# A change to a kernel

A Trainium2 kernel in raw Bass. Each change is traced through the code before it is run; then its result is given, and at the end why.

## The inputs

From the reference program:

~~~python
kernel_name = 'mk_macaron_d2_jaxref_r4_8c5c6d'
~~~

The reference program's inputs, by name, type and shape:

~~~text
L0_attn_x: float32 [8, 512, 256]
L0_attn_wq: float32 [256, 256]
L0_attn_wk: float32 [256, 256]
L0_attn_wv: float32 [256, 256]
L0_attn_in_proj_w: float32 [768, 256]
L0_attn_in_proj_b: float32 [768]
L0_attn_out_w: float32 [256, 256]
L0_attn_out_b: float32 [256]
L0_ffn_Wg: float32 [256, 8]
L0_ffn_W1: float32 [8, 256, 1024]
L0_ffn_b1: float32 [8, 1024]
L0_ffn_W2: float32 [8, 1024, 256]
L0_ffn_b2: float32 [8, 256]
L1_attn_w_q: float32 [16, 256, 64]
L1_attn_w_k: float32 [16, 256, 64]
L1_attn_w_v: float32 [16, 256, 64]
L1_attn_w_o: float32 [1024, 256]
L1_ffn_gate_w: float32 [16, 256]
L1_ffn_w1: float32 [16, 256, 128]
L1_ffn_w2: float32 [16, 128, 256]
L1_ffn_w3: float32 [16, 256, 128]
L1_ffn_ws1: float32 [256, 256]
L1_ffn_ws2: float32 [256, 256]
L1_ffn_ws3: float32 [256, 256]
~~~

## The kernel

This version passes the check below. Parts that the changes do not touch are left out, as marked.

~~~python
import concourse.bass as bass
from concourse import mybir
from contextlib import ExitStack
import numpy as np
F32 = mybir.dt.float32
F32R = mybir.dt.float32r
BF16 = mybir.dt.bfloat16
I32 = mybir.dt.int32
ALU = mybir.AluOpType
ACT = mybir.ActivationFunctionType
AX = mybir.AxisListType
ds = bass.ds
P = 128
TOK, D = 4096, 256
NT = TOK // P
KC = D // P
GT = 4
GTOK = GT * P
NG = NT // GT
BATCH, SEQ = 8, 512
EPS = 1e-5
E0, CAP, FF = 8, 1024, 1024
# ... lines 23 to 29 stand in the diff
    def __init__(self, eng, sem):
        self.eng, self.sem, self.base, self.n = eng, sem, 0, 0
    def mark(self, ins):
        ins.then_inc(self.sem, 1)
        self.n += 1
    def link(self, ins):
        self.mark(ins)
        self.wait()
    def wait(self):
        self.eng.wait_ge(self.sem, self.base + self.n)
    def enter(self, base):
        self.base, self.n = base, 0
def mm3(pe, out, a_hi, a_lo, b_hi, b_lo, start, stop):
    pe.matmul(out, a_hi, b_hi, start=start, stop=False, skip_group_check=True)
    pe.matmul(out, a_hi, b_lo, start=False, stop=False, skip_group_check=True)
    return pe.matmul(out, a_lo, b_hi, start=False, stop=stop, skip_group_check=True)
def row_stats(dve, st, arrived, xs, stats, mean, var, rstd, tmp, half):
    for t in range(stats.shape[1]):
        if t % GT == 0:
            arrived(t // GT)
        last = dve.bn_stats(stats[:, t], xs[:, t])
    st.link(last)
    me, mo = stats[:, :, 1], stats[:, :, 4]
    st.mark(dve.tensor_tensor(mean[:], me, mo, ALU.add))
    st.mark(dve.tensor_tensor(tmp[:], me, mo, ALU.subtract))
    st.link(dve.tensor_tensor(var[:], stats[:, :, 2], stats[:, :, 5], ALU.add))
    st.link(dve.tensor_tensor(tmp[:], tmp[:], tmp[:], ALU.mult))
    st.mark(dve.tensor_scalar(mean[:], mean[:], 0.5, None, ALU.mult))
    st.mark(dve.tensor_scalar(tmp[:], tmp[:], 0.25, EPS, ALU.mult, ALU.add))
    st.wait()
    st.link(dve.scalar_tensor_tensor(var[:], var[:], 1.0 / D, tmp[:], ALU.mult, ALU.add))
    st.link(dve.tensor_scalar(half[:], var[:].bitcast(I32), 1, None, ALU.logical_shift_right))
    st.link(dve.tensor_scalar(rstd[:].bitcast(I32), half[:], -1.0, float(0x5F3759DF), ALU.mult, ALU.add))
    for _ in range(4):
        st.link(dve.tensor_tensor(tmp[:], rstd[:], rstd[:], ALU.mult))
        st.link(dve.tensor_tensor(tmp[:], tmp[:], var[:], ALU.mult))
        st.link(dve.tensor_scalar(tmp[:], tmp[:], -0.5, 1.5, ALU.mult, ALU.add))
        st.link(dve.tensor_tensor(rstd[:], rstd[:], tmp[:], ALU.mult))
class Pools:
# ... lines 69 to 73 left out
    def sb(self, name, shape, dt=F32):
        words = int(np.prod(shape[1:]))
        if words > self.SMALL or dt not in (F32, I32) or shape[0] != P:
            return self.ctx.enter_context(self.nc.sbuf_tensor(f"{self.tag}_{name}", shape, dt))
        if self.at + words > self.PACK:
            self.pack = self.ctx.enter_context(self.nc.sbuf_tensor(f"{self.tag}_small{self.packs}", [P, self.PACK], F32))
            self.packs, self.at = self.packs + 1, 0
        part = self.pack[:, self.at:self.at + words]
        self.at += words
        if dt != F32:
            part = part.bitcast(dt)
        dims = "abcd"[:len(shape) - 1]
        if len(dims) > 1:
            part = part.rearrange(f"p ({' '.join(dims)}) -> p {' '.join(dims)}", **dict(zip(dims, shape[1:])))
        return part
    def ps(self, name, shape, dt=F32):
        return self.ctx.enter_context(self.nc.psum_tensor(f"{self.tag}_{name}", shape, dt))
    def sem(self, name):
        return self.nc.alloc_semaphore(name=f"{self.tag}_{name}")
def ffn0_route(nc, tag, x_in, x_out, rows, wg, const, idx):
    with ExitStack() as ctx:
# ... lines 95 to 101 stand in the diff
        half = sb("half", [P, NT], I32)
        wg_sb = sb("wg", [P, KC, E0])
        logit = sb("logit", [P, E0, NT])
        gate = sb("gate", [P, NT, E0])
# ... lines 106 to 126 stand in the diff
        lt = ps("lt", [P, 512])
# ... lines 128 to 136 stand in the diff
        xv = x_in.rearrange("(t p) d -> p t d", p=P)
        ov = x_out.rearrange("(t p) d -> p t d", p=P)
        rv = rows.rearrange("(t p) d -> p t d", p=P)
        ident = const[:, C_ID:C_ID + P]
# ... lines 141 to 146 stand in the diff
                sp.dma_start(xs[:, g * GT:(g + 1) * GT], xv[:, g * GT:(g + 1) * GT]).then_inc(loaded[g], 16)
                if g == 0:
                    sp.dma_start(wg_sb[:], wg.rearrange("(k p) e -> p k e", p=P)).then_inc(c_loaded, 16)
            for g in range(NG):
                sp.wait_ge(loaded[g], 16)
                sp.dma_start(ov[:, g * GT:(g + 1) * GT], xs[:, g * GT:(g + 1) * GT]).then_inc(stored, 16)
            sp.wait_ge(gate_ready, 1)
            sp.dma_start(rv[:, :, D:ROW], gate[:]).then_inc(stored, 16)
            sp.wait_ge(stored, 16 * (NG + 1))
        @block.gpsimd
# ... lines 157 to 165 stand in the diff
                act.wait_ge(tp_ready, g + 1)
                if g >= 2:
                    act.wait_ge(lg_ready, g - 1)
                for k in range(KC):
                    last = act.activation(xT[:, g % 2, k], tp[:, g % 2, k], ACT.Copy)
                last.then_inc(xt_ready, 1)
            act.wait_ge(dve_for_pe, 1)
# ... lines 173 to 178 stand in the diff
                pe.wait_ge(xn_ready, g + 1)
                if g >= 2:
# ... lines 181 to 187 stand in the diff
                for t in range(GT):
                    for k in range(KC):
                        last = pe.matmul(lg[:, g * GT + t], xT[:, g % 2, k, t * P:(t + 1) * P], wg_sb[:, k],
                                         start=(k == 0), stop=(k == KC - 1), skip_group_check=True)
                last.then_inc(lg_ready, 1)
            pe.wait_ge(c_loaded, 16)
            transposes(0)
            for g in range(NG):
                if g + 1 < NG:
                    transposes(g + 1)
                logits(g)
            pe.wait_ge(dve_for_pe, 1)
            for h in range(2):
                last = pe.transpose(lt[:, h * P:(h + 1) * P], logit[:].rearrange("p e (s h) -> p h (e s)", h=2)[:, h], ident)
            last.then_inc(pe_done, 1)
            pe.wait_ge(dve_for_pe, 2)
            pe.transpose(sm[0:1, 0:P], top[:, 0:1], ident).then_inc(pe_done, 1)
# ... lines 205 to 213 stand in the diff
            pe.wait_ge(dve_for_pe, 5)
            for h in range(2):
# ... lines 216 to 240 stand in the diff
            dve.tensor_copy(logit[:], lg[:].rearrange("p t e -> p e t")).then_inc(dve_for_pe, 1)
            dve.wait_ge(pe_done, 1)
            st.link(dve.tensor_copy(lk[:], lt[:, 0:2 * P]))
            dve.tensor_reduce(top[:, 0:1], lk[:], AX.X, ALU.max, apply_absolute_value=True).then_inc(dve_for_pe, 1)
            dve.wait_ge(pe_done, 2)
            st.link(dve.tensor_reduce(top[0:1, 2:3], sm[0:1, 0:P], AX.X, ALU.max))
# ... lines 247 to 266 stand in the diff
            st.link(dve.tensor_tensor(tie[:], ge[:], over[:], ALU.subtract))
            st.mark(dve.tensor_tensor_scan(pre_over[:], over[:], over[:], 0.0, ALU.add, ALU.bypass))
            st.link(dve.tensor_tensor_scan(pre_tie[:], tie[:], tie[:], 0.0, ALU.add, ALU.bypass))
            dve.tensor_copy(tot2[:, 0:1], pre_over[:, 2 * P - 1:2 * P])
            dve.tensor_copy(tot2[:, 1:2], pre_tie[:, 2 * P - 1:2 * P]).then_inc(dve_for_pe, 1)
            dve.wait_ge(pe_done, 4)
            st.link(dve.tensor_copy(offs[:], sm[:, 0:4]))
            st.link(dve.tensor_tensor(off_tie[:], offs[:, 1:2], offs[:, 2:3], ALU.add))
            st.mark(dve.scalar_tensor_tensor(pre_over[:], pre_over[:], offs[:, 0:1], over[:], ALU.add, ALU.mult))
            st.link(dve.scalar_tensor_tensor(pre_tie[:], pre_tie[:], off_tie[:], tie[:], ALU.add, ALU.mult))
            dve.tensor_tensor(place[:], pre_over[:], pre_tie[:], ALU.add).then_inc(dve_for_pe, 1)
            dve.wait_ge(pe_done, 5)
            flat = lambda a: a[:].rearrange("p h e s -> p (h e s)")
            st.link(dve.tensor_scalar(flat(slot_i), lt[:, 0:2 * P], -1.0, None, ALU.add))
# ... lines 281 to 287 stand in the diff
            st.link(dve.tensor_tensor(hot_c[:], flat(col_f).unsqueeze(2).to_broadcast([P, n_col, CC]),
                                      iota8[:].unsqueeze(1).to_broadcast([P, n_col, CC]), ALU.is_equal))
            st.mark(dve.tensor_scalar(ids[:, :, 0:CC], hot_c[:], const[:, C_PART:C_PART + 1], None, ALU.mult))
            for h in range(2):
                tiles = const[:, C_TILE:C_TILE + NT].rearrange("p (s h) -> p h s", h=2)[:, h]
                hv = lambda a: a.rearrange("p (h e s) c -> p h e s c", h=2, e=E0)[:, h]
                for e in range(E0):
# ... lines 295 to 308 stand in the diff
def ffn0_experts(nc, tag, rows, x_out, w1, b1, w2, b2, const, idx):
    with ExitStack() as ctx:
        pool = Pools(nc, ctx, tag)
        sb, ps, sem = pool.sb, pool.ps, pool.sem
        HALF = CAP // GTOK
        N = HALF * FC
        WCOL = KC * FF + FC * D
        WP = WCOL // N
        raw = sb("raw", [P, 2, WCOL])
        w_hi, w_lo = sb("w_hi", [P, 2, WCOL], F32R), sb("w_lo", [P, 2, WCOL], F32R)
        b1_sb = sb("b1", [P, 2, FC])
        b2_sb = sb("b2", [P, 2, D])
        xg = sb("xg", [P, CC, ROW])
        gates = sb("gates", [P, 2, CC])
        x_hi, x_lo = sb("x_hi", [P, KC, CAP], F32R), sb("x_lo", [P, KC, CAP], F32R)
        hid = sb("hid", [P, 2, GTOK])
        h_hi, h_lo = sb("h_hi", [P, 2, GTOK], F32R), sb("h_lo", [P, 2, GTOK], F32R)
        y = sb("y", [P, HALF, GT, D])
        h_ps = ps("h_ps", [P, 2, 512])
        t_ps = ps("t_ps", [P, 2, 512])
        o_ps = ps("o_ps", [P, HALF, GT, D])
# ... lines 330 to 340 left out
        ident = const[:, C_ID:C_ID + P]
# ... lines 342 to 349 left out
        def _(sp):
            def weights(e, b):
# ... lines 352 to 354 left out
                sp.dma_start(b2_sb[:, b], b2v[e].to_broadcast([P, D])).then_inc(b2_in[b], 16)
# ... lines 356 to 361 left out
            for e in range(2, E0):
                following(e, e % 2)
        @block.gpsimd
        def _(gp):
            def gather(e):
                for c in range(CC):
                    gp.indirect_dma_start(out=xg[:, c], out_offset=None, in_=rows,
                                          in_offset=bass.IndirectOffsetOnAxis(ap=idx[:, e, c:c + 1], axis=0)).then_inc(gathered, 16)
            def body(e, more):
# ... lines 371 to 374 left out
                for c in range(CC):
# ... lines 376 to 379 left out
                    gp.indirect_dma_start(out=x_out, out_offset=bass.IndirectOffsetOnAxis(ap=idx[:, e, c:c + 1], axis=0),
                                          in_=y[:, c // GT, c % GT], in_offset=None, compute_op=ALU.add).then_inc(added, 16)
            gather(0)
            for e in range(E0):
                body(e, e + 1 < E0)
            gp.wait_ge(added, E0 * 16 * CC)
        @block.tensor
        def _(pe):
            def transposes(e):
                pe.wait_ge(gathered, (e + 1) * (16 * CC))
                for j in range(CC // 2):
                    if j >= 2:
                        pe.wait_ge(x_lo_done, e * (CC // 2) + (j - 1))
                    for c in range(2):
                        for k in range(KC):
                            last = pe.transpose(t_ps[:, j % 2, (k * 2 + c) * P:(k * 2 + c + 1) * P],
                                                xg[:, 2 * j + c, k * P:(k + 1) * P], ident)
# ... lines 397 to 429 left out
            with pe.Fori(0, E0 // 2 - 1) as i:
                body(i * 2 + 1, 1, True)
                body(i * 2 + 2, 0, True)
            body(E0 - 1, 1, False)
        @block.scalar
        def _(act):
# ... lines 436 to 447 left out
            def body(e, b, more):
                act.wait_ge(b1_in[b], (e // 2 + 1) * 16 if isinstance(e, int) else loads_of(e, b))
                for n in range(N):
# ... lines 451 to 454 left out
                    act.activation(hid[:, n % 2], h_ps[:, n % 2], ACT.Gelu, bias=b1_sb[:, b, f:f + 1]).then_inc(hid_ready, 1)
# ... lines 456 to 466 left out
            def scale_y(e, b, g):
# ... lines 468 to 470 left out
                for t in range(GT):
                    last = act.activation(y[:, g, t], y[:, g, t], ACT.Copy, scale=gates[:, b, g * GT + t:g * GT + t + 1])
# ... lines 473 to 477 left out
            with act.Fori(0, E0 // 2 - 1) as i:
                body(i * 2 + 1, 1, True)
                body(i * 2 + 2, 0, True)
            body(E0 - 1, 1, False)
        @block.vector
        def _(dve):
# ... lines 484 to 495 left out
            def xg_gate(e, b):
                return xg[:, :, D + e] if isinstance(e, int) else xg[:, :, ds(e + D, 1)].rearrange("p c o -> p (c o)")
            def add_b2(e, b, g):
# ... lines 499 to 503 left out
                dve.tensor_tensor(y[:, g], o_ps[:, g], b2_sb[:, b].unsqueeze(1).to_broadcast([P, GT, D]),
                                  ALU.add).then_inc(y_sum, 1)
# ... lines 506 to 520 left out
            with dve.Fori(0, E0 // 2 - 1) as i:
                body(i * 2 + 1, 1, True)
                body(i * 2 + 2, 0, True)
            body(E0 - 1, 1, False)
# ... lines 525 to 528 left out
def moe(nc, tag, x_in, x_out, gate_w, w1, w3, w2, const):
    with ExitStack() as ctx:
        pool = Pools(nc, ctx, tag)
        sb, ps, sem = pool.sb, pool.ps, pool.sem
        xs = sb("xs", [P, NT, D])
        x_hi, x_lo = sb("x_hi", [P, KC, TOK], F32R), sb("x_lo", [P, KC, TOK], F32R)
        xn = sb("xn", [P, 2, GT, D])
        stats = sb("stats", [P, NT, 6])
        mean, var, rstd, tmp = (sb(n, [P, NT]) for n in ("mean", "var", "rstd", "tmp"))
        half = sb("half", [P, NT], I32)
        gw, gw_hi, gw_lo = sb("gw", [P, KC, E1]), sb("gw_hi", [P, KC, E1], F32R), sb("gw_lo", [P, KC, E1], F32R)
        coef = sb("coef", [P, NT, UNITS])
        sc = sb("sc", [P, NT, E1])
        q = sb("q", [P, NT, E1])
        q2 = sb("q2", [P, NT, E1])
        best = sb("best", [P, NT, 8])
        r1, r2 = sb("r1", [P, NT]), sb("r2", [P, NT])
        g1, g2 = sb("g1", [P, NT, EG]), sb("g2", [P, NT, EG])
# ... lines 547 to 554 left out
        xn_ready, t_ready, x_hi_done, x_lo_done = (sem(n) for n in ("xn_ready", "t_ready", "x_hi_done", "x_lo_done"))
# ... lines 556 to 561 left out
        ident = const[:, C_ID:C_ID + P]
        block = ctx.enter_context(nc.Block())
        t_ps = [h1_ps, h3_ps]
        lg_ps = o_ps[:].rearrange("p b t d -> p (b t d)")[:, 0:NT * E1].rearrange("p (t e) -> p t e", e=E1)
# ... lines 566 to 573 left out
        def _(sp):
            def weights(u, b):
                for n, w in enumerate((w1, w3)):
# ... lines 577 to 579 left out
            sp.dma_start(xs[:, 0:GT], xv[:, 0:GT]).then_inc(loaded[0], 16)
# ... lines 581 to 583 left out
            for g in range(1, NG):
                sp.dma_start(xs[:, g * GT:(g + 1) * GT], xv[:, g * GT:(g + 1) * GT]).then_inc(loaded[g], 16)
# ... lines 586 to 588 left out
            for g in range(NG):
                sp.wait_ge(o_used, (UNITS - 1) * NG + g + 1)
                sp.dma_start(ov[:, g * GT:(g + 1) * GT], xs[:, g * GT:(g + 1) * GT]).then_inc(stored, 16)
            sp.wait_ge(stored, 16 * NG)
        @block.tensor
        def _(pe):
            def transposes(g):
                pe.wait_ge(xn_ready, g + 1)
                if g >= 2:
                    pe.wait_ge(x_lo_done, g - 1)
                for t in range(GT):
                    for k in range(KC):
                        last = pe.transpose(t_ps[k][:, g % 2, t * P:(t + 1) * P], xn[:, g % 2, t, k * P:(k + 1) * P], ident)
# ... lines 602 to 648 left out
            with pe.Fori(1, UNITS // 2) as i:
# ... lines 650 to 653 left out
        def _(act):
# ... lines 655 to 688 left out
            with act.Fori(0, UNITS // 2 - 1) as i:
# ... lines 690 to 693 left out
        def _(dve):
# ... lines 695 to 697 left out
            row_stats(dve, st, lambda g: dve.wait_ge(loaded[g], 16), xs, stats, mean, var, rstd, tmp, half)
# ... lines 699 to 701 left out
            def normalise(g):
                if g >= 2:
                    dve.wait_ge(t_ready, g - 1)
                for t in range(GT):
                    n = g * GT + t
                    last = dve.tensor_scalar(xn[:, g % 2, t], xs[:, n], mean[:, n:n + 1], rstd[:, n:n + 1],
                                             ALU.subtract, ALU.mult)
                last.then_inc(xn_ready, 1)
# ... lines 710 to 719 left out
            wide = lambda a: a[:].unsqueeze(2).to_broadcast([P, NT, E1])
# ... lines 721 to 725 left out
            st.link(dve.tensor_reduce(r1[:], q[:], AX.X, ALU.add))
            st.link(dve.reciprocal(r2[:], r1[:]))
            st.link(dve.tensor_tensor(sc[:], q[:], wide(r2), ALU.mult))
            by_group = lambda a: a[:].rearrange("p t (g m) -> p t g m", g=EG)
            st.link(dve.tensor_reduce(g1[:], by_group(sc), AX.X, ALU.max))
            mine = g1[:].unsqueeze(3).to_broadcast([P, NT, EG, EG])
            other = g1[:].unsqueeze(2).to_broadcast([P, NT, EG, EG])
            st.mark(dve.tensor_tensor(by_group(q), other, mine, ALU.is_gt))
            st.link(dve.tensor_tensor(by_group(q2), other, mine, ALU.is_equal))
# ... lines 735 to 737 left out
            st.link(dve.tensor_tensor(q[:], q[:], q2[:], ALU.add))
            st.link(dve.tensor_reduce(g2[:], by_group(q), AX.X, ALU.add))
            st.link(dve.tensor_scalar(g1[:], g2[:], TOPG - 0.5, None, ALU.is_lt))
            st.link(dve.tensor_tensor(by_group(q), by_group(sc), g1[:].unsqueeze(3).to_broadcast([P, NT, EG, E1 // EG]), ALU.mult))
            for t in range(NT):
                last = dve.max(best[:, t], q[:, t])
            st.link(last)
            fourth = best[:, :, TOPK - 1:TOPK].to_broadcast([P, NT, E1])
            st.mark(dve.tensor_tensor(q2[:], q[:], fourth, ALU.is_equal))
            st.link(dve.tensor_tensor(q[:], q[:], fourth, ALU.is_gt))
            st.link(dve.tensor_reduce(r1[:], q[:], AX.X, ALU.add))
            flat = lambda a: a[:].rearrange("p t e -> p (t e)")
            keep = coef[:].rearrange("p t u -> p (t u)")[:, 0:NT * E1]
            st.link(dve.memset(keep, 1.0))
            st.link(dve.memset(keep.rearrange("p (t e) -> p t e", e=E1)[:, :, 0], 0.0))
            pre = hid[:, 0, 0:NT * E1]
            st.link(dve.tensor_tensor_scan(pre, keep, flat(q2), 0.0, ALU.mult, ALU.add))
            pre3 = pre.rearrange("p (t e) -> p t e", e=E1)
            st.link(dve.tensor_tensor(pre3, pre3, wide(r1), ALU.add))
            st.link(dve.scalar_tensor_tensor(pre, pre, TOPK + 0.5, flat(q2), ALU.is_lt, ALU.mult))
            st.link(dve.tensor_tensor(q[:], q[:], pre3, ALU.add))
            st.mark(dve.scalar_tensor_tensor(coef[:, :, 0:E1], sc[:], 0.5, q[:], ALU.mult, ALU.mult))
            st.mark(dve.memset(coef[:, :, E1:UNITS], 0.5))
            st.wait()
            def step(b, g, first, u, head=False):
# ... lines 763 to 767 left out
                dve.tensor_tensor(hid[:, g % 2], s1[:, g % 2], h3_ps[:, g % 2], ALU.mult).then_inc(hid_ready, 1)
# ... lines 769 to 772 left out
            def add(g, first, u):
# ... lines 774 to 777 left out
                for t in range(GT):
                    tile = g * GT + t
                    c = coef[:, tile, u:u + 1] if isinstance(u, int) else coef[:, tile, ds(u, 1)]
                    last = dve.scalar_tensor_tensor(xs[:, tile], o_ps[:, g % 2, t], c, xs[:, tile], ALU.mult, ALU.add)
                last.then_inc(o_used, 1)
            def unit(b, first, u, more):
                for g in range(NG):
                    step(b, g, first, u + 1 if more else None)
                    if g >= 1:
                        add(g - 1, first, u)
                    elif not isinstance(u, int) or u > 0:
                        add(NG - 1, first - NG, u - 1)
            unit(0, 0, 0, True)
            with dve.Fori(0, UNITS // 2 - 1) as i:
# ... lines 792 to 794 left out
            add(NG - 1, (UNITS - 1) * NG, UNITS - 1)
H0, DK0 = 16, 16
OCT = 8
QT = SEQ // P
# ... lines 799 to 801 left out
def attention0(nc, tag, x_in, x_out, wq, wk, wv, wqi, wki, wvi, b_in, b_row, wo, rope, mask, const):
    SCALE = DK0 ** -0.5
    with ExitStack() as ctx:
        pool = Pools(nc, ctx, tag)
        sb, ps, sem = pool.sb, pool.ps, pool.sem
# ... lines 807 to 810 left out
        bias = sb("bias", [P, 2, KC])
# ... lines 812 to 815 left out
        xs, xn, x_res, y = (sb(n, [P, GT, D]) for n in ("xs", "xn", "x_res", "y"))
        stats = sb("stats", [P, GT, 6])
        mean, var, rstd, tmp = (sb(n, [P, GT]) for n in ("mean", "var", "rstd", "tmp"))
# ... lines 819 to 836 left out
        xn_ready, x_hi_done = sem("xn_ready"), sem("x_hi_done")
# ... lines 838 to 846 left out
        ident = const[:, C_ID:C_ID + P]
# ... lines 848 to 875 left out
        def wait_slot(eng, count, octet, o, j):
            before = slot(o, j)[1]
            if not isinstance(octet, int) or (octet - o) * UNIT + before >= 0:
                eng.wait_ge(count, octet * UNIT + (before - o * UNIT + 1))
# ... lines 880 to 899 left out
        def over_batches(eng, batch, prepare=None, each=lambda b: None):
            batch(0, 0, True, False)
            with eng.Fori(0, BATCH // 2 - 1) as i:
                each(i)
                batch(i * 2 + 1, 1, False, False)
                batch(i * 2 + 2, 0, False, False)
            each(BATCH // 2 - 1)
            batch(BATCH - 1, 1, False, True)
        @block.sync
        def _(sp):
            views = [w.rearrange("(k p) c -> p k c", p=P) for w in (wq, wk, wv, wqi, wki, wvi, wo)]
            sp.dma_start(xs[:], xv[0]).then_inc(xs_in, 16)
            for n, view in enumerate(views):
# ... lines 913 to 915 left out
                if n == 1:
                    sp.dma_start(bias[:], b_in).then_inc(c_in, 16)
                    sp.dma_start(rows_b[:], b_row.rearrange("(o n) d -> o n d", o=1).to_broadcast([P, 2, D])).then_inc(c_in, 16)
# ... lines 919 to 922 left out
            for b in range(BATCH):
                if b + 1 < BATCH:
                    sp.wait_ge(xn_ready, b + 1)
                    sp.dma_start(xs[:], xv[b + 1]).then_inc(xs_in, 16)
# ... lines 927 to 934 left out
        def _(pe):
# ... lines 936 to 940 left out
            def job(kind, o, b, batch):
                if kind == "x":
                    pe.wait_ge(xn_ready, batch + 1)
                elif kind in ("q2", "k2", "v2"):
                    pe.wait_ge(r_lo_done, batch * 3 + ("q2", "k2", "v2").index(kind) + 1)
                for m in range(2):
# ... lines 947 to 949 left out
                    if kind == "x":
                        for t in range(GT):
                            last = pe.transpose(out[:, t * P:(t + 1) * P], xn[:, t, m * P:(m + 1) * P], ident)
# ... lines 953 to 958 left out
                    else:
                        w = "qkv".index(kind[0]) + (3 if kind[1] == "2" else 0)
                        hi, lo = (x_hi, x_lo) if kind[1] == "1" else (r_hi, r_lo)
                        for k in range(KC):
                            c = k * D + m * P
                            last = mm3(pe, out, w_hi[:, w, c:c + P], w_lo[:, w, c:c + P], hi[:, k], lo[:, k], k == 0, k == KC - 1)
                    last.then_inc(m_ready[m], 1)
            def batch(b, buf, first, last_one):
                def scores(octet, o, j, following=False):
# ... lines 968 to 979 left out
                    rows, cols = slice(32 * g, 32 * g + 32), slice(qt * P, kw)
                    out = s_ps[:, slot(o, j)[0]]
                    mm3(pe, out[:, 0:kw], q_hi[rows, sb_, c, cols], q_lo[rows, sb_, c, cols], k_hi[rows, sb_, odd, c, 0:kw],
                        k_lo[rows, sb_, odd, c, 0:kw], True, False)
                    pe.matmul(out[:, kw - P:kw], ident_b[:], mask_b[:], start=False, stop=True,
                              skip_group_check=True).then_inc(s_ready, 1)
                def turn_p(octet, o, j):
# ... lines 987 to 990 left out
                    for kt in range(o // 2 + 1):
                        last = pe.transpose(t_ps[:, j % 2, kt * P:(kt + 1) * P], prob[:, slot(o, j)[0], kt * P:(kt + 1) * P], ident)
# ... lines 993 to 1004 left out
                def spread_sums(octet, o, b):
                    pe.wait_ge(wide_ready, octet + 1)
                    out = take(0, "r", o, b, last_one)
                    pe.transpose(out[:, 0:P], wide[:, (o - 1) % 2], ident).then_inc(m_ready[0], 1)
# ... lines 1009 to 1015 left out
            def values(octet, o, buf):
# ... lines 1017 to 1021 left out
                for odd in range(2):
                    for kt in range(qt + 1):
                        for g in range(4):
                            last = pe.matmul(z_ps[32 * g:32 * g + 32, 0, 0:P], v[:, buf, kt, 4 * c + g, odd],
                                             pt[:, o % 2, 4 * odd + g, kt], start=(odd == 0 and kt == 0),
                                             stop=(odd == 1 and kt == qt), skip_group_check=True)
# ... lines 1028 to 1041 left out
            pe.transpose(take(0, "r", "end", BATCH)[:, 0:P], wide[:, 1], ident).then_inc(m_ready[0], 1)
# ... lines 1043 to 1045 left out
        def _(act):
            def copy(out, in_, done, **more):
                act.activation(out, in_, ACT.Copy, **more).then_inc(done, 1)
            def job(kind, o, b, batch, buf):
# ... lines 1050 to 1056 left out
                for m in range(2):
# ... lines 1058 to 1060 left out
                    elif kind == "q2":
                        act.activation(q_hi[:, buf, m], m_ps[:, m], ACT.Identity, bias=bias[:, 0, m:m + 1]).then_inc(q_hi_done, 1)
                    elif kind == "k2":
                        act.activation(kf_hi[:, m], m_ps[:, m], ACT.Identity, bias=bias[:, 1, m:m + 1]).then_inc(kf_hi_done, 1)
            def batch(b, buf, first, last_one):
                def exp(octet, o, j, following=False):
# ... lines 1067 to 1071 left out
                    act.activation(prob[:, at, 0:kw], s_ps[:, at, 0:kw], ACT.Exp, bias=nmx[:, at:at + 1], scale=SCALE,
                                   accum_out=sums[:, o % 2, j:j + 1]).then_inc(p_ready, 1)
# ... lines 1074 to 1101 left out
            copy(ident_b[:], ident, c_done)
# ... lines 1103 to 1113 left out
        def _(gp):
            one = const[:, C_POW:C_POW + 1].to_broadcast([P, P])
            def rotate(n, kind, o, b):
# ... lines 1117 to 1120 left out
                gp.tensor_tensor(r_f[:, 0], turn[:, 0], turn[:, 1], ALU.add).then_inc(gp_own, 1)
# ... lines 1122 to 1125 left out
            def keys(batch, buf, b):
                for m in range(2):
                    gp.wait_ge(m_done[m], number(m, "k2", 0, b) + 1)
                for odd in range(2):
                    m = even_odd[:, odd:odd + 1].unsqueeze(2).to_broadcast([P, KC, SEQ])
                    gp.tensor_tensor(k_hi[:, buf, odd], kf_hi[:].bitcast(F32), m, ALU.mult).then_inc(k_done, 1)
                    gp.tensor_tensor(k_lo[:, buf, odd], kf_lo[:].bitcast(F32), m, ALU.mult).then_inc(k_done, 1)
# ... lines 1133 to 1145 left out
            def widen(octet, at):
                gp.wait_ge(inv_ready, octet + 1)
                each = inv[:, at].rearrange("p (odd g) -> p g odd", odd=2).unsqueeze(3).to_broadcast([P, 4, 2, DK0])
                gp.tensor_tensor(wide[:, at].rearrange("p (g odd i) -> p g odd i", g=4, odd=2), each,
                                 one.rearrange("p (g odd i) -> p g odd i", g=4, odd=2), ALU.mult).then_inc(wide_ready, 1)
            def add_bias(b, tile, n):
                gp.wait_ge(m_done[1], n + 1)
                at = tile % GT
                gp.tensor_tensor(y[:, at], y[:, at], rows_b[:, 1], ALU.add).then_inc(y_ready, 1)
            for n, kind in enumerate(("q1", "k1", "v1")):
# ... lines 1156 to 1163 left out
        def _(dve):
            st = Steps(dve, own)
            def lo(out, in_, hi, done):
                dve.tensor_tensor(out, in_, hi.bitcast(F32), ALU.subtract).then_inc(done, 1)
            def normalise(batch):
                row_stats(dve, st, lambda g: dve.wait_ge(xs_in, batch * 16 + 16), xs, stats, mean, var, rstd, tmp, half)
                for t in range(GT):
                    last = dve.tensor_scalar(xn[:, t], xs[:, t], mean[:, t:t + 1], rstd[:, t:t + 1], ALU.subtract, ALU.mult)
                last.then_inc(xn_ready, 1)
            def job(kind, o, b, batch, buf):
                if kind == "x":
                    for m in range(2):
                        dve.wait_ge(x_hi_done, batch * 2 + (m + 1))
                        lo(x_lo[:, m], m_ps[:, m], x_hi[:, m], m_done[m])
                elif kind.endswith("1"):
# ... lines 1179 to 1181 left out
                    for m in range(2):
                        dve.wait_ge(m_ready[m], number(m, kind, o, b) + 1)
                        dve.tensor_tensor(turn[:, 2 * m], m_ps[:, m], cos[:], ALU.mult)
                        dve.tensor_tensor(turn[:, 3 - 2 * m], m_ps[:, m], sin[:], ALU.mult).then_inc(m_done[m], 1)
                elif kind in ("q2", "k2"):
                    w = "qk".index(kind[0])
                    for m in range(2):
# ... lines 1189 to 1192 left out
                        dve.scalar_tensor_tensor(out, m_ps[:, m], bias[:, w, m:m + 1], hi.bitcast(F32), ALU.add,
                                                 ALU.subtract).then_inc(m_done[m], 1)
                else:
                    for m in range(2):
                        dve.wait_ge(m_ready[m], number(m, kind, o, b) + 1)
                        for t in range(2):
                            kt = 2 * m + t
                            place = v[:, buf, kt].rearrange("p h o i -> p h (o i)")
                            for odd in range(2):
                                src = m_ps[:, m, t * D:(t + 1) * D].rearrange("p (h o i) -> p h o i", o=2, i=DK0)[:, :, odd]
                                row = rows_b[:, 0].rearrange("p (h o i) -> p h o i", o=2, i=DK0)[:, :, odd]
                                last = dve.tensor_tensor(place[:, :, odd * 48:odd * 48 + DK0], src, row, ALU.add)
                        last.then_inc(m_done[m], 1)
            def z_out(octet, n):
# ... lines 1207 to 1210 left out
                dve.tensor_tensor(zf[:], z_ps[:, 0, 0:P], rt[:], ALU.mult).then_inc(zf_ready, 1)
            def z_lo_part(octet, o):
                dve.wait_ge(z_hi_done, octet + 1)
                lo(z_lo[:, (o // 2) % 2, o % 2], zf[:], z_hi[:, (o // 2) % 2, o % 2], z_lo_done)
# ... lines 1215 to 1217 left out
            def residual(b, tile, n):
# ... lines 1219 to 1224 left out
                dve.tensor_tensor(y[:, at], m_ps[:, 1, 0:D], x_res[:, at], ALU.add).then_inc(m_done[1], 1)
            def batch(b, buf, first, last_one):
                def maximum(octet, o, j, following=False):
# ... lines 1228 to 1231 left out
                    dve.tensor_scalar(nmx[:, at:at + 1], mx[:, at:at + 1], -SCALE, None, ALU.mult).then_inc(mx_ready, 1)
# ... lines 1233 to 1255 left out
            for n in range(NW):
                dve.wait_ge(wh_done, n + 1)
                lo(w_lo[:, n], raw[:, n % 2], w_hi[:, n], wl_done)
# ... lines 1259 to 1268 left out
            def at_top(i):
# ... lines 1270 to 1272 left out
                st.enter(i * (2 * per) + counted[1])
            over_batches(dve, counting, each=at_top)
# ... lines 1275 to 1282 left out
def attention1(nc, tag, x_in, x_out, wq, wk, wv, wo, const):
    SCALE = DK1 ** -0.5
    with ExitStack() as ctx:
        pool = Pools(nc, ctx, tag)
        sb, ps, sem = pool.sb, pool.ps, pool.sem
# ... lines 1288 to 1291 left out
        xs, xn, x_sum, y = (sb(n, [P, GT, D]) for n in ("xs", "xn", "x_sum", "y"))
        stats = sb("stats", [P, GT, 6])
        mean, var, rstd, tmp = (sb(n, [P, GT]) for n in ("mean", "var", "rstd", "tmp"))
# ... lines 1295 to 1309 left out
        xn_ready, x_hi_done = sem("xn_ready"), sem("x_hi_done")
# ... lines 1311 to 1317 left out
        ident = const[:, C_ID:C_ID + P]
# ... lines 1319 to 1365 left out
        def _(sp):
            views = [w.rearrange("(k p) c -> p k c", p=P) for w in (wq, wk, wv, wo)]
            for n, view in enumerate(views):
# ... lines 1369 to 1371 left out
                if n == 0:
                    sp.dma_start(xs[:], xv[0]).then_inc(xs_in, 16)
            for b in range(BATCH):
# ... lines 1375 to 1377 left out
                if b + 1 < BATCH:
                    sp.wait_ge(sum_ready, b + 1)
                    sp.dma_start(xs[:], xv[b + 1]).then_inc(xs_in, 16)
# ... lines 1381 to 1384 left out
        def _(pe):
# ... lines 1386 to 1390 left out
            def transpose_x(pr, b, batch):
                pe.wait_ge(xn_ready, batch + 1)
                for k in range(KC):
                    out = take(k, "x", pr, b)
                    for t in range(GT):
                        last = pe.transpose(out[:, t * P:(t + 1) * P], xn[:, t, k * P:(k + 1) * P], ident)
# ... lines 1397 to 1414 left out
            def scores(pair, pr, j, buf, job=None):
# ... lines 1416 to 1421 left out
                rows, cols = slice(h * DK1, (h + 1) * DK1), slice(qt * P, (qt + 1) * P)
                mm3(pe, s_ps[:, slot(pr, j)[0]], q_hi[rows, buf, cols], q_lo[rows, buf, cols], k_hi[rows, buf], k_lo[rows, buf],
                    True, True).then_inc(s_ready, 1)
            def transpose_p(pair, pr, j):
# ... lines 1426 to 1429 left out
                for kt in range(QT):
                    last = pe.transpose(t_ps[:, j % 2, kt * P:(kt + 1) * P], prob[:, slot(pr, j)[0], kt * P:(kt + 1) * P], ident)
                last.then_inc(t_ready, 1)
            def values(pair, part, buf, job):
# ... lines 1434 to 1439 left out
                for kt in range(part * 2, part * 2 + 2):
                    for h in range(2):
                        rows = slice(h * DK1, (h + 1) * DK1)
                        last = pe.matmul(z_ps[rows, 0], v[:, buf, kt, rows], pt[:, buf, h, kt], start=(kt == 0),
                                         stop=(kt == QT - 1), skip_group_check=True)
                if part:
                    last.then_inc(pv_ready, 1)
            def spread_sums(pair, buf, pr, b):
                pe.wait_ge(wide_ready, pair + 1)
                out = take(1, "r", pr, b)
                for qt in range(QT):
                    last = pe.transpose(out[:, qt * P:(qt + 1) * P], wide[:, buf, qt].rearrange("p h c -> p (h c)"), ident)
# ... lines 1452 to 1499 left out
            with pe.Fori(1, BATCH - 1) as b:
# ... lines 1501 to 1509 left out
        def _(act):
            def copy(out, in_, done):
                act.activation(out, in_, ACT.Copy).then_inc(done, 1)
            def exp(pair, pr, j, sbuf):
# ... lines 1514 to 1519 left out
                act.activation(prob[:, at], s_ps[:, at], ACT.Exp, bias=nmx[:, at:at + 1], scale=SCALE,
                               accum_out=sums[:, sbuf, j:j + 1]).then_inc(p_ready, 1)
# ... lines 1522 to 1591 left out
            with act.Fori(1, BATCH - 1) as b:
# ... lines 1593 to 1597 left out
        def _(gp):
            one = const[:, C_POW:C_POW + 1].unsqueeze(2).unsqueeze(3).to_broadcast([P, QT, 2, DK1])
            def widen(pair, buf):
                gp.wait_ge(inv_ready, pair + 1)
                each = inv[:, buf].rearrange("p (h t) -> p t h", h=2).unsqueeze(3).to_broadcast([P, QT, 2, DK1])
                gp.tensor_tensor(wide[:, buf], each, one, ALU.mult).then_inc(wide_ready, 1)
            def batch(b, first):
                for pr in range(PAIRS):
                    widen(b * PAIRS + pr, pr % 2)
                    if pr == 1:
# ... lines 1608 to 1610 left out
                        gp.wait_ge(xn_ready, b + 1)
                        gp.tensor_tensor(x_sum[:], xs[:], xn[:], ALU.add).then_inc(sum_ready, 1)
            batch(0, True)
            with gp.Fori(1, BATCH) as b:
                batch(b, False)
        @block.vector
        def _(dve):
            st = Steps(dve, own)
            NORM = 9 + 16
            def maximum(pair, pr, j):
# ... lines 1621 to 1625 left out
                dve.tensor_scalar(nmx[:, at], mx[:, at], -SCALE, None, ALU.mult).then_inc(mx_ready, 1)
# ... lines 1627 to 1629 left out
            def normalise(batch):
                row_stats(dve, st, lambda g: dve.wait_ge(xs_in, batch * 16 + 16), xs, stats, mean, var, rstd, tmp, half)
                for t in range(GT):
                    last = dve.tensor_scalar(xn[:, t], xs[:, t], mean[:, t:t + 1], rstd[:, t:t + 1], ALU.subtract, ALU.mult)
                last.then_inc(xn_ready, 1)
            def lo(out, in_, hi, done):
# ... lines 1636 to 1650 left out
            def z_out(pair, buf, pr, b):
# ... lines 1652 to 1655 left out
                dve.tensor_tensor(zf[:], z_ps[:, 0], rt[:], ALU.mult).then_inc(zf_ready, 1)
# ... lines 1657 to 1659 left out
            def residual(half_, pr, b, batch):
# ... lines 1661 to 1664 left out
                rows = slice(half_ * 2, half_ * 2 + 2)
# ... lines 1666 to 1721 left out
def program(nc, x, wg, w1, b1, w2, b2, wq, wk, wv, wqi, wki, wvi, b_in, b_row, wo, rope, mask,
            gate, m1, m3, m2, aq, ak, av, ao, constants, out):
    hold = [nc.dram_tensor(f"x{n}_dram", (TOK, D), F32, kind="Internal").ap() for n in range(2)]
    rows = nc.dram_tensor("rows_dram", (TOK, ROW), F32, kind="Internal").ap()
    with ExitStack() as ctx:
        const = ctx.enter_context(nc.sbuf_tensor("const", [P, C_END], F32))
        const_in = ctx.enter_context(nc.semaphore("const_in"))
        with nc.Block() as block:
            @block.sync
            def _(sp):
                sp.dma_start(const[:], constants).then_inc(const_in, 16)
# ... lines 1733 to 1812 left out
~~~

## The check

Each version is built for the chip and then run in the instruction-level simulator with its race detector on. The run must end, and the outputs must be finite and agree with the reference within bounds. A version can fail by a data race, a semaphore race, a deadlock, NaN or inf, wrong values, a read of memory that it has not written, or a refusal by the build. The simulator fills memory that was never written with NaN and refuses most reads of bytes that still belong to an earlier tile.

## Change 1, to the kernel above

~~~diff
--- before.py
+++ after.py
@@ -23,7 +23,7 @@
 FC = FF // P
 CC = CAP // P
 SEG = P // E0
-NSTEP = 28
+ROUNDS, WAYS, HOT = 14, 3, 8
 ROW = D + E0
 C_ID, C_BLK, C_TRI, C_POW, C_IOTA, C_PART, C_TILE, C_END = 0, 128, 256, 384, 416, 544, 545, 577
 class Steps:
@@ -95,7 +95,7 @@
         pool = Pools(nc, ctx, tag)
         sb, ps, sem = pool.sb, pool.ps, pool.sem
         xs = sb("xs", [P, NT, D])
-        xn = sb("xn", [P, 2, GT, D])
+        xn = sb("xn", [P, NT, D])
         xT = sb("xT", [P, 2, KC, GTOK])
         stats = sb("stats", [P, NT, 6])
         mean, var, rstd, tmp = (sb(n, [P, NT]) for n in ("mean", "var", "rstd", "tmp"))
@@ -106,21 +106,25 @@
         lk = sb("lk", [P, 2 * P])
         top = sb("top", [P, 4])
         bound = sb("bound", [P, 1])
-        steps = sb("steps", [P, NSTEP + 1])
-        lo, cand, count, got, high = (sb(n, [P, 1]) for n in ("lo", "cand", "count", "got", "high"))
+        units = sb("units", [P, ROUNDS + 1])
+        lo, many, high = (sb(n, [P, 1]) for n in ("lo", "many", "high"))
+        cand, count, got = (sb(n, [P, WAYS]) for n in ("cand", "count", "got"))
         over, tie, ge, pre_over, pre_tie = (sb(n, [P, 2 * P]) for n in ("over", "tie", "ge", "pre_over", "pre_tie"))
         tot2 = sb("tot2", [P, 2])
         offs = sb("offs", [P, 4])
         off_tie = sb("off_tie", [P, 1])
         place = sb("place", [P, 2 * P])
         slot_i, col_i, row_i = (sb(n, [P, 2, E0, SEG], I32) for n in ("slot_i", "col_i", "row_i"))
-        col_f, row_f = (sb(n, [P, 2, E0, SEG]) for n in ("col_f", "row_f"))
+        col_f = sb("col_f", [P, 2, E0, SEG])
         iota8 = sb("iota8", [P, CC])
         iota_b = sb("iota_b", [P, P], BF16)
+        row_b = sb("row_b", [P, 2, E0, SEG], BF16)
         hot_c = sb("hot_c", [P, 2 * E0 * SEG, CC])
         ids = sb("ids", [P, 2 * E0 * SEG, 2 * CC], BF16)
-        NA = 8
-        hot_r = sb("hot_r", [P, NA, P], BF16)
+        hot_r = sb("hot_r", [P, 2, HOT, P], BF16)
+        hot_a = sb("hot_a", [P, 2, HOT, P], BF16)
+        away = sb("away", [P, HOT, P])
+        minus_row = sb("minus_row", [P, 2, E0, SEG])
         id_sb = sb("id_sb", [P, E0, 2 * CC])
         tp = ps("tp", [P, 2, 2, 512])
         lg = ps("lg", [P, NT, E0])
@@ -128,9 +132,10 @@
         sm = ps("sm", [P, 512])
         idp = ps("idp", [P, E0, 2 * CC])
         loaded, c_loaded = [sem(f"loaded{g}") for g in range(NG)], sem("c_loaded")
-        xn_ready, xn_stored = sem("xn_ready"), [sem("xn_stored0"), sem("xn_stored1")]
+        xn_ready, xn_stored = sem("xn_ready"), sem("xn_stored")
         tp_ready, xt_ready, lg_ready = sem("tp_ready"), sem("xt_ready"), sem("lg_ready")
         gate_ready, own, stored, act_own = sem("gate_ready"), sem("own"), sem("stored"), sem("act_own")
+        rows_ready, act_hot, act_used = sem("rows_ready"), sem("act_hot"), sem("act_used")
         pe_done, dve_for_pe = sem("pe_done"), sem("dve_for_pe")
         cnt_ready, tot_ready = sem("cnt_ready"), sem("tot_ready")
         hot_ready, hot_used, idp_ready = sem("hot_ready"), sem("hot_used"), sem("idp_ready")
@@ -141,6 +146,9 @@
         same_expert = const[:, C_BLK:C_BLK + P]
         before = const[:, C_TRI:C_TRI + P]
         block = ctx.enter_context(nc.Block())
+        GROUPS = [(e, h, s0) for e in range(E0) for h in range(2) for s0 in range(0, SEG, HOT)]
+        by_dve = [g for n, g in enumerate(GROUPS) if n % 4 != 3]
+        by_act = [g for n, g in enumerate(GROUPS) if n % 4 == 3]
         @block.sync
         def _(sp):
             for g in range(NG):
@@ -157,9 +165,8 @@
         def _(pool_e):
             for g in range(NG):
                 pool_e.wait_ge(xn_ready, g + 1)
-                pool_e.dma_start(rv[:, g * GT:(g + 1) * GT, 0:D], xn[:, g % 2]).then_inc(xn_stored[g % 2], 16)
-            pool_e.wait_ge(xn_stored[0], 16 * NG // 2)
-            pool_e.wait_ge(xn_stored[1], 16 * NG // 2)
+                pool_e.dma_start(rv[:, g * GT:(g + 1) * GT, 0:D], xn[:, g * GT:(g + 1) * GT]).then_inc(xn_stored, 16)
+            pool_e.wait_ge(xn_stored, 16 * NG)
         @block.scalar
         def _(act):
             for g in range(NG):
@@ -173,6 +180,18 @@
             act.activation(gate[:], logit[:].rearrange("p e t -> p t e"), ACT.Sigmoid).then_inc(act_own, 1)
             act.wait_ge(act_own, 1)
             act.activation(gate[:], gate[:], ACT.Copy, scale=0.5).then_inc(gate_ready, 1)
+            act.wait_ge(rows_ready, 1)
+            for n, (e, h, s0) in enumerate(by_act):
+                if n >= 2:
+                    act.wait_ge(act_used, n - 1)
+                if n >= 1:
+                    act.wait_ge(act_hot, n)
+                for m in range(HOT):
+                    last = act.activation(away[:, m], const[:, C_IOTA:C_IOTA + P], ACT.Square,
+                                          bias=minus_row[:, h, e, s0 + m:s0 + m + 1])
+                last.then_inc(act_own, 1)
+                act.wait_ge(act_own, n + 2)
+                act.activation(hot_a[:, n % 2], away[:], ACT.Relu, scale=-1.0, bias=const[:, C_POW:C_POW + 1]).then_inc(act_hot, 1)
         @block.tensor
         def _(pe):
             def transposes(g):
@@ -181,7 +200,7 @@
                     pe.wait_ge(xt_ready, g - 1)
                 for t in range(GT):
                     for k in range(KC):
-                        last = pe.transpose(tp[:, g % 2, k, t * P:(t + 1) * P], xn[:, g % 2, t, k * P:(k + 1) * P], ident)
+                        last = pe.transpose(tp[:, g % 2, k, t * P:(t + 1) * P], xn[:, g * GT + t, k * P:(k + 1) * P], ident)
                 last.then_inc(tp_ready, 1)
             def logits(g):
                 pe.wait_ge(xt_ready, g + 1)
@@ -205,9 +224,9 @@
             pe.wait_ge(dve_for_pe, 3)
             pe.matmul(sm[:, 128:129], const[0:1, C_POW:C_POW + 1].to_broadcast([1, P]),
                       top[0:1, 1:2], start=True, stop=True).then_inc(pe_done, 1)
-            with pe.Fori(0, NSTEP) as i:
+            with pe.Fori(0, ROUNDS) as i:
                 pe.wait_ge(cnt_ready, i + 1)
-                pe.matmul(sm[:, 0:1], same_expert, count[:], start=True, stop=True).then_inc(tot_ready, 1)
+                pe.matmul(sm[:, 0:WAYS], same_expert, count[:], start=True, stop=True).then_inc(tot_ready, 1)
             pe.wait_ge(dve_for_pe, 4)
             pe.matmul(sm[:, 0:2], before, tot2[:], start=True, stop=True)
             pe.matmul(sm[:, 2:4], same_expert, tot2[:], start=True, stop=True, skip_group_check=True).then_inc(pe_done, 1)
@@ -216,25 +235,30 @@
                 last = pe.transpose(lt[:, h * P:(h + 1) * P], place[:, h * P:(h + 1) * P], ident)
             last.then_inc(pe_done, 1)
             pe.wait_ge(dve_for_pe, 6)
-            for e in range(E0):
-                for t in range(NT):
-                    n = e * NT + t
-                    pe.wait_ge(hot_ready, n + 1)
-                    col = (t % 2) * E0 * SEG + e * SEG + t // 2
-                    last = pe.matmul(idp[:, e], hot_r[:, n % NA], ids[:, col], start=(t == 0), stop=(t == NT - 1),
-                                     skip_group_check=True)
-                    last.then_inc(hot_used, 1)
+            def place_ids(group, rows):
+                e, h, s0 = group
+                for n in range(HOT):
+                    col = h * E0 * SEG + e * SEG + s0 + n
+                    last = pe.matmul(idp[:, e], rows[:, n], ids[:, col], start=(h == 0 and s0 + n == 0),
+                                     stop=(h == 1 and s0 + n == SEG - 1), skip_group_check=True)
+                return last
+            for n, group in enumerate(GROUPS):
+                m = n // 4
+                if n % 4 == 3:
+                    pe.wait_ge(act_hot, m + 1)
+                    place_ids(group, hot_a[:, m % 2]).then_inc(act_used, 1)
+                else:
+                    m = m * 3 + n % 4
+                    pe.wait_ge(hot_ready, m + 1)
+                    place_ids(group, hot_r[:, m % 2]).then_inc(hot_used, 1)
         @block.vector
         def _(dve):
             st = Steps(dve, own)
             row_stats(dve, st, lambda g: dve.wait_ge(loaded[g], 16), xs, stats, mean, var, rstd, tmp, half)
             for g in range(NG):
-                if g >= 2:
-                    dve.wait_ge(xn_stored[g % 2], 16 * (g // 2))
-                    dve.wait_ge(tp_ready, g - 1)
                 for t in range(GT):
                     n = g * GT + t
-                    last = dve.tensor_scalar(xn[:, g % 2, t], xs[:, n], mean[:, n:n + 1], rstd[:, n:n + 1],
+                    last = dve.tensor_scalar(xn[:, n], xs[:, n], mean[:, n:n + 1], rstd[:, n:n + 1],
                                              ALU.subtract, ALU.mult)
                 last.then_inc(xn_ready, 1)
             dve.wait_ge(lg_ready, NG)
@@ -247,20 +271,24 @@
             dve.tensor_scalar(top[0:1, 1:2], top[0:1, 2:3], 1.001, 1e-30, ALU.mult, ALU.add).then_inc(dve_for_pe, 1)
             dve.wait_ge(pe_done, 3)
             st.link(dve.tensor_copy(bound[:], sm[:, 128:129]))
-            st.mark(dve.tensor_scalar(steps[:], const[:, C_POW:C_POW + NSTEP + 1], bound[:], None, ALU.mult))
-            st.mark(dve.tensor_scalar(lo[:], bound[:], -1.0, None, ALU.mult))
-            st.link(dve.tensor_scalar(cand[:], bound[:], 0.0, None, ALU.mult))
+            quarter = const[:, C_POW + 1:C_POW + 2 * ROUNDS + 3].rearrange("p (r two) -> p r two", two=2)[:, :, 0]
+            ways = const[:, C_IOTA + 1:C_IOTA + 1 + WAYS]
+            st.mark(dve.tensor_scalar(units[:], quarter, bound[:], None, ALU.mult))
+            st.link(dve.tensor_scalar(lo[:], bound[:], -1.0, None, ALU.mult))
+            st.link(dve.scalar_tensor_tensor(cand[:], ways, units[:, 0:1], lo[:].to_broadcast([P, WAYS]), ALU.mult, ALU.add))
             base = st.n
-            with dve.Fori(0, NSTEP) as i:
+            with dve.Fori(0, ROUNDS) as i:
                 st.enter(i * 3 + base)
-                dve.tensor_scalar(ge[:], lk[:], cand[:], None, ALU.is_ge, ALU.add, accum_out=count[:]).then_inc(cnt_ready, 1)
+                for n in range(WAYS):
+                    last = dve.tensor_scalar(ge[:], lk[:], cand[:, n:n + 1], None, ALU.is_ge, ALU.add, accum_out=count[:, n:n + 1])
+                last.then_inc(cnt_ready, 1)
                 dve.wait_ge(tot_ready, i + 1)
-                st.link(dve.tensor_scalar(got[:], sm[:, 0:1], CAP - 0.5, steps[:, ds(i, 1)], ALU.is_ge, ALU.mult))
-                st.mark(dve.tensor_scalar(cand[:], lo[:], got[:], steps[:, ds(i + 1, 1)], ALU.add, ALU.add))
-                st.mark(dve.tensor_scalar(lo[:], lo[:], got[:], None, ALU.add))
-                st.wait()
-            st.enter(NSTEP * 3 + base)
-            st.link(dve.tensor_scalar(high[:], lo[:], steps[:, NSTEP - 1:NSTEP], None, ALU.add))
+                st.link(dve.tensor_scalar(got[:], sm[:, 0:WAYS], CAP - 0.5, None, ALU.is_ge, ALU.add, accum_out=many[:]))
+                st.link(dve.scalar_tensor_tensor(lo[:], many[:], units[:, ds(i, 1)], lo[:], ALU.mult, ALU.add))
+                st.link(dve.scalar_tensor_tensor(cand[:], ways, units[:, ds(i + 1, 1)], lo[:].to_broadcast([P, WAYS]),
+                                                 ALU.mult, ALU.add))
+            st.enter(ROUNDS * 3 + base)
+            st.link(dve.tensor_scalar(high[:], lo[:], units[:, ROUNDS - 1:ROUNDS], None, ALU.add))
             st.mark(dve.tensor_scalar(over[:], lk[:], high[:], None, ALU.is_ge))
             st.mark(dve.tensor_scalar(ge[:], lk[:], lo[:], None, ALU.is_ge))
             st.wait()
@@ -281,7 +309,8 @@
             st.mark(dve.tensor_scalar(flat(col_i), flat(slot_i), 7, None, ALU.arith_shift_right))
             st.link(dve.tensor_scalar(flat(row_i), flat(slot_i), 127, None, ALU.bitwise_and))
             st.mark(dve.tensor_copy(flat(col_f), flat(col_i)))
-            st.mark(dve.tensor_copy(flat(row_f), flat(row_i)))
+            dve.tensor_copy(flat(row_b), flat(row_i))
+            dve.tensor_scalar(flat(minus_row), flat(row_i), -1.0, None, ALU.mult).then_inc(rows_ready, 1)
             st.mark(dve.tensor_copy(iota8[:], const[:, C_IOTA:C_IOTA + CC]))
             st.link(dve.tensor_copy(iota_b[:], const[:, C_IOTA:C_IOTA + P]))
             n_col = 2 * E0 * SEG
@@ -295,14 +324,15 @@
                     last = dve.tensor_tensor(hv(ids[:, :, CC:2 * CC])[:, e], hv(hot_c[:])[:, e],
                                       tiles.unsqueeze(2).to_broadcast([P, SEG, CC]), ALU.mult)
             last.then_inc(dve_for_pe, 1)
-            for e in range(E0):
-                for t in range(NT):
-                    n = e * NT + t
-                    if n >= NA:
-                        dve.wait_ge(hot_used, n - NA + 1)
-                    dve.tensor_scalar(hot_r[:, n % NA], iota_b[:], row_f[:, t % 2, e, t // 2:t // 2 + 1], None,
-                                      ALU.is_equal).then_inc(hot_ready, 1)
-            dve.wait_ge(hot_used, E0 * NT)
+            for n, group in enumerate(by_dve):
+                if n >= 2:
+                    dve.wait_ge(hot_used, n - 1)
+                e, h, s0 = group
+                each = row_b[:, h, e, s0:s0 + HOT].unsqueeze(2).to_broadcast([P, HOT, P])
+                dve.tensor_tensor(hot_r[:, n % 2], iota_b[:].unsqueeze(1).to_broadcast([P, HOT, P]), each,
+                                  ALU.is_equal).then_inc(hot_ready, 1)
+            dve.wait_ge(hot_used, len(by_dve))
+            dve.wait_ge(act_used, len(by_act))
             st.link(dve.tensor_copy(id_sb[:], idp[:]))
             dve.scalar_tensor_tensor(idx[:], id_sb[:, :, CC:2 * CC], float(P), id_sb[:, :, 0:CC],
                                      ALU.mult, ALU.add)
~~~

### Trace

**Step 1. Inventory.**
- Constants: `NSTEP` goes; `ROUNDS, WAYS, HOT = 14, 3, 8` come.
- Buffers: `xn` becomes `[P, NT, D]`. `units`, `many`, `[P,3]` `cand/count/got`, `row_b`, `hot_a`, `away` and `minus_row` are new, and `hot_r` is reshaped.
- Semaphores: `xn_stored` becomes one; `rows_ready`, `act_hot` and `act_used` are new.
- `GROUPS`, `by_dve` and `by_act` are new.
- GpSimd: row stores read the full `xn`.
- Scalar: every fourth one-hot group is built there.
- PE: transposes are reindexed, the count matmul writes `sm[:, 0:3]`, and `place_ids` works by groups.
- Vector: two waits are dropped, the search is four-way, and one-hots come eight at a time.

**Step 2. Space.** `xn` grows from 8 KiB to 32 KiB. `hot_r` is 2·8·128·2 = 4 KiB (was 2), `hot_a` 4 KiB, `away` 4 KiB. The large buffers are `xs` 32, `xn` 32, `xT` 8, `hot_c` 8, `ids` 8 and the one-hots 12 KiB, with a few KiB for each remaining family. That is far below about 208 KiB.

**Step 3. Removed waits on `xn`.** The vector engine dropped `xn_stored[g % 2]` and `tp_ready, g - 1`. Both protected reuse of a half of `xn`. Now `xn[:, n]` with n = 0..31 is written once. The store of group g and the PE both wait for `xn_ready` ≥ g+1. `tp` reuse keeps its own `pe.wait_ge(xt_ready, g - 1)`. For g=7 the store reads tiles 28..31. The shared `xn_stored` is waited on only at 16·8 = 128, the full sum, so no partial completion can satisfy it.

**Step 4. Search arithmetic.** `quarter` covers `C_POW+1` to `C_POW+31`, 30 columns, viewed as 15 pairs; it takes power columns 1, 3, ..., 29. The old search had `lo=-bound`, `cand=0` and `steps[0]` as the first step, so column j holds 2^-j. The units are bound/2, bound/8, ..., and `units[13]` is bound·2^-27, the old last step. `ways` are iota columns 1, 2, 3. First trip: candidates are -b/2, 0, b/2. If two pass, `many` = 2 and `lo` = 0; the next candidates are b/8, b/4, 3b/8. The last trip reads `units[14]`, column 29, inside the 32 power columns; the resulting `cand` is never used. Does rounding break the invariant? `cand` and the new `lo` are both the product plus `lo`, so `lo` equals the last passing candidate. `high = lo + units[13]` has the rounding slack the old form had.

**Step 5. Search synchronisation.** Trip i: three count operations, the last increments `cnt_ready`; the PE waits i+1, and `tot_ready` returns i+1. The increment sits on the last of three instructions of a strict FIFO queue, so the earlier `count` columns are complete. `row_stats` uses the same pattern, marking only its last `bn_stats`. `count` is rewritten only after `tot_ready`, when the matmul has read it. `sm` is read by `got`, which is linked before the next `cnt_ready`, so there is no bank conflict.

**Step 6. Three writes of `ge` back to back.** Can they collide? `ge` is not read inside the loop, so the overlaps are write after write on one engine. The Trainium skill describes VectorE as a strict FIFO whose next operation does not start until the pipe empties, and warns only that a read after write is not made safe. Nothing reads `ge` until it is rewritten after the loop and `st.wait()` has passed. The orderly completion relied on in step 5 also orders these writes. This keeps some residual risk, since the detector's treatment is not printed.

**Step 7. `own` counts.** Before the loop: mark, link, link, then `base = st.n`. Each trip links `got`, `lo` and `cand`, so `i*3+base` is right, and after 14 trips `ROUNDS*3+base` holds. `many` is an accumulator output read after its link. `units` is marked before the linked `lo`, whose wait covers both. Broadcasting `lo` to `[P,3]` is a zero-step read; all operands start at partition 0. The one-source compare reading PSUM has one PSUM input.

**Step 8. `row_b` and `minus_row`.** Both follow the link on `row_i`. `minus_row` increments `rows_ready`, awaited by the scalar engine. `row_b` has no mark, but the later `st.link(dve.tensor_copy(iota_b...` waits on a later instruction of the same FIFO, and one more link follows before the first `each`. Values 0..127 are exact in bf16.

**Step 9. Scalar one-hots.** `away` = (iota - row)², then Relu(1 - away): 1 on a match, 0 for distance 1 or more. The bias 1.0 is power column 0. An unplaced token has slot -1, row 127 and column -1; `ids` is zero there, so its one-hot adds nothing. `act_own` is 1 after the gate; group 0 reaches 2 and waits 2; group 7 waits 9. `away` is rewritten after `act_hot` ≥ n. `hot_a[n%2]` is rewritten after `act_used` ≥ n-1, which means group n-2 was consumed: n=2 needs 1, n=7 needs 6.

**Step 10. PE groups.** `GROUPS` has 8·2·2 = 32 entries: 24 vector, 8 scalar. n=0,1,2 map to m=0,1,2; n=3 to scalar 0; n=4 to m=3; n=30 to 7·3+2=23; n=31 to scalar 7. These match the lists. `hot_used` for n=2 needs 1, for n=23 needs 22. Could the producers deadlock? Each may run two groups ahead and the PE consumes in order. From the vector engine the scalar one-hots need only `rows_ready`, issued before `dve_for_pe` 6.

**Step 11. Accumulation in `idp`.** The tile is 8·16·4 = 512 bytes, one bank. Start falls at h=0, s=0 and stop at h=1, s=15, so 32 matmuls form each expert's sum. Experts run one after another, so clearing the bits for e=1 leaves e=0's finished data intact. Column h·128+e·16+s equals the old index. The sums are small integers and exact in another order. The vector engine waits for `hot_used` 24 and `act_used` 8 before reading `idp`.

**Step 12. Shapes.** `iota_b` unsqueezed and `each` both give `[P, 8, 128]` bf16, matching `hot_r[:, n % 2]`. `row_f`, `NA` and `NSTEP` have no remaining printed use. The definition of `SMALL` is left out, so whether `units` is packed exactly as `steps` was cannot be read.

**Step 13. Weighing.** No fault was established. The riskiest new access is the triple write of `ge` with the shared increment. It is closed by in-order execution on that engine, and by `last.then_inc(cnt_ready, 1)` with the `tot_ready` wait before any later use. The ring counts and search values close as well. The forecast is a pass.

Verdict before the run: it passes the check (chance of passing: 80 in 100).

### Result

The version failed with a data race.

~~~text
RaceCondition: Single-core race (core 0)
WRITE(ar_small2) without proper synchronization with prior op WRITE(ar_small2) which is DVE instruction #99, but this WRITE is only synchronized with DVE instructions through #98.
Prior Instruction I-857 : DVE TensorScalarPtr out=[dt.float32@ar_small2_set:[[1024, 128], [1, 256]], dt.float32@ar_small1_set+282:[[1024, 128], [1, 1]]] in=[dt.float32@ar_small1_set:[[1024, 128], [1, 256]], dt.float32@ar_small1_set+279:[[1024, 128], [1, 1]]] op0=AluOpType.is_ge reverse0=False op1=AluOpType.add reverse1=False apply_transpose=False is_tensor_scalar_addr=False is_scalar_tensor_tensor=False is_tensor_tensor_scan=False negate_second_output=False 
Current Instruction I-858 : DVE TensorScalarPtr out=[dt.float32@ar_small2_set:[[1024, 128], [1, 256]], dt.float32@ar_small1_set+283:[[1024, 128], [1, 1]]] in=[dt.float32@ar_small1_set:[[1024, 128], [1, 256]], dt.float32@ar_small1_set+280:[[1024, 128], [1, 1]]] op0=AluOpType.is_ge reverse0=False op1=AluOpType.add reverse1=False apply_transpose=False is_tensor_scalar_addr=False is_scalar_tensor_tensor=False is_tensor_tensor_scan=False negate_second_output=False 
~~~

## Trying a fix

The message names two neighbouring compares of the search, I-857 and I-858. Their full outputs are the same 256 columns of `ar_small2`, while their accumulators go to columns 282 and 283 and their scalars come from 279 and 280. So the shared output is `ge`, written with n=0 and n=1. I-857 is DVE instruction #99, and I-858 is ordered only through #98. Change 1 turned one compare per trip into `for n in range(WAYS):` without a wait between writes. Step 6 raised this overlap and wrongly closed it by queue order. The n=2 compare has the same fault. A repair must give each compare its own output, or a wait or an explicit drain. The loop never reads these outputs, and `over` and `tie` are idle until after it, so separate outputs leave the `own` counts alone.

~~~diff
--- before.py
+++ after.py
@@ -281,5 +281,6 @@
                 st.enter(i * 3 + base)
                 for n in range(WAYS):
-                    last = dve.tensor_scalar(ge[:], lk[:], cand[:, n:n + 1], None, ALU.is_ge, ALU.add, accum_out=count[:, n:n + 1])
+                    last = dve.tensor_scalar((ge, over, tie)[n][:], lk[:], cand[:, n:n + 1], None, ALU.is_ge, ALU.add,
+                                             accum_out=count[:, n:n + 1])
                 last.then_inc(cnt_ready, 1)
                 dve.wait_ge(tot_ready, i + 1)
~~~

Within a trip the three compares now write disjoint buffers and disjoint `count` columns. The linked `got`, `lo` and `cand` separate them from the next trip and from the final writes of `over`, `ge` and `tie`. No space is added, and `i * 3 + base` still holds. The remaining risk is a later fault hidden by this early stop, in the scalar one-hots or the regrouped matmuls; their counts close when recounted, so a pass is likely. Chance of passing: 85 in 100.

The patched version passed the check.

The patched version passed, so the race on `ge` is gone and no second fault showed in the check; it was not run on a chip. The patch cures the reported race: the three compares of a trip write disjoint buffers. It adds no wait and gives up no part of the four-way search. Its price is that `over` and `tie` serve as scratch during the loop.

## Why change 1 failed

The deciding rule comes from the message: a second DVE write to the same bytes needs synchronization with the first, even though both are on the DVE queue.

On a chip the pair looks harmless, so only the checker objects. The loop never reads `ge`, and `dve.tensor_scalar(ge[:], lk[:], lo[:], None, ALU.is_ge)` rewrites it after waits. The useful results go to separate `count` columns. Not run on a chip.

Before the change, the loop held one `ge` write per trip, followed by `dve.wait_ge(tot_ready, i + 1)` and an `own` wait.

The trace in hindsight. Step 6 found the exact access, then closed it wrongly: "The orderly completion relied on in step 5 also orders these writes." It assumed that VectorE queue order satisfies a race detector. It also cited the pipe emptying without the Trainium skill's qualification in "VectorE: DVE Perf Modes": a next operation that is not held starts earlier. That page's warning that the drain does not make a same-engine read-after-write safe was read as permission for write-after-write.

Step 5's comparison with `row_stats` does not carry over to `ge`. There each `bn_stats` writes its own `stats[:, t]`, and one `st.link(last)` is enough. Between successive writes of `tmp`, `row_stats` puts a completion wait, by `st.link` or `st.wait`, while this loop has nothing between three writes of `ge`.

Step 13 repeats step 6's error. The counts of steps 7, 9 and 10 hold on recount.

To carry over. When one instruction becomes several on VectorE, check every output, including a discarded elementwise output beside `accum_out`. On VectorE, back-to-back writes to the same bytes need a completion wait or an explicit drain between them, or outputs that do not overlap, to satisfy this race detector.
